# A change to a kernel

A Trainium2 kernel in raw Bass. Each change is traced through the code before it is run; then its result is given, and at the end why.

## The inputs

The reference program's inputs, by name, type and shape:

~~~text
L0_attn_x: float32 [4, 1024, 128]
L0_attn_ln1_w: float32 [128]
L0_attn_ln1_b: float32 [128]
L0_attn_ln2_w: float32 [128]
L0_attn_ln2_b: float32 [128]
L0_attn_time_decay: float32 [128]
L0_attn_time_first: float32 [128]
L0_attn_tmk: float32 [128]
L0_attn_tmv: float32 [128]
L0_attn_tmr: float32 [128]
L0_attn_att_kw: float32 [128, 128]
L0_attn_att_vw: float32 [128, 128]
L0_attn_att_rw: float32 [128, 128]
L0_attn_att_ow: float32 [128, 128]
L0_attn_f_tmk: float32 [128]
L0_attn_f_tmr: float32 [128]
L0_attn_f_kw: float32 [512, 128]
L0_attn_f_rw: float32 [128, 128]
L0_attn_f_vw: float32 [128, 512]
L0_ffn_Wr: float32 [8, 128]
L0_ffn_W1: float32 [8, 512, 128]
L0_ffn_b1: float32 [8, 512]
L0_ffn_W2: float32 [8, 128, 512]
L0_ffn_b2: float32 [8, 128]
~~~

## The kernel

This version passes the check below. Parts that the changes do not touch are left out, as marked.

~~~python
import numpy as np
import concourse.bass as bass
from concourse import mybir
from contextlib import ExitStack
P = 128
BATCH, TIME, CH = 4, 1024, 128
TOK = 512
NT = TOK // P
CHUNKS = BATCH * TIME // TOK
PAIR = TIME // TOK
EXP = 8
HID = 512
HC = HID // P
EPS = 1e-5
NEG_BIG = -1e38
MASKED = -3e38
# ... lines 17 to 31 stand in the diff
    gpsimd=("moe_added",), sync=("out_stored",),
)
def build(nc, x, vec, projs, fk, fv, wr, w1, b1, w2, b2, out):
# ... lines 35 to 37 left out
    with ctx:
        def sb(name, shape, dt=f32):
            return ctx.enter_context(nc.sbuf_tensor(name, shape, dt))
        def sem(name):
            return ctx.enter_context(nc.semaphore(name))
        vec_sb = sb("vec_sb", [P, VECTORS])
        negw = sb("negw", [P, 1])
        proj_sb = sb("proj_sb", [P, len(PROJ), P])
        fk_sb = sb("fk_sb", [P, HID])
        fv_sb = sb("fv_sb", [P, HC, P])
# ... lines 48 to 54 stand in the diff
        rank = sb("rank", [P, EXP])
        neg_half = sb("neg_half", [P, NT])
        x_tok = [sb(f"x_tok{i}", [P, NT, CH]) for i in range(2)]
        xn_tok = [sb(f"xn_tok{i}", [P, NT, CH]) for i in range(2)]
        z_tok = sb("z_tok", [P, NT, CH])
# ... lines 60 to 66 stand in the diff
        ra, rb, rz = sb("ra", [P, NT]), sb("rb", [P, NT]), sb("rz", [P, NT])
        r2 = sb("r2", [P, NT])
        lg = sb("lg", [P, NT, EXP])
# ... lines 70 to 74 left out
        f1, f2 = sb("f1", [P, NT]), sb("f2", [P, NT])
        gap, ed = sb("gap", [P, NT]), sb("ed", [P, NT])
        dn, g1, g2 = sb("dn", [P, NT]), sb("g1", [P, NT]), sb("g2", [P, NT])
# ... lines 78 to 107 stand in the diff
        Y = bank("ps_y")
        A = [bank(f"ps_a{i}") for i in range(4)]
        w_dram = nc.dram_tensor("w_scratch", [CHUNKS, EXP, TOK], f32, kind="Internal").ap()
# ... lines 111 to 119 stand in the diff
            least = n * off + k
            ahead = n if any(name in names for names in AHEAD.values()) else 0
            if isinstance(b, int):
                if PAIR * n * b + least > 0:
                    eng.wait_ge(S[name], PAIR * n * b + least + ahead)
            else:
                assert least + ahead > 0, (name, off, k)
                eng.wait_ge(S[name], b * (PAIR * n) + (least + ahead))
        def signal_ahead(eng, which):
            for name in AHEAD[which]:
                eng.sem_inc(S[name], EVENTS[name])
        def steps(eng, own):
            count = [0]
            def step(ins):
                count[0] += 1
                ins.then_inc(own, 1)
                return count[0]
            def after(n):
                eng.wait_ge(own, n)
# ... lines 139 to 144 left out
        def schedule(eng, slot, restart=None):
# ... lines 146 to 155 left out
            last = CHUNKS // PAIR - 1
# ... lines 157 to 159 left out
        def has(b, off):
            return not isinstance(b, int) or 0 <= PAIR * b + off < CHUNKS
        def bcast(t):
            return t[:].rearrange("p (n o) -> p n o", o=1).to_broadcast([P, NT, EXP])
        block = ctx.enter_context(nc.Block())
        @block.sync
        def _(sp):
            signal_ahead(sp, "sync")
# ... lines 168 to 202 stand in the diff
        def _(pe):
            def split_mm(dst, w_h, w_l, a_h, a_l):
                nc.tensor.matmul(dst, w_h, a_h, start=True, stop=False)
                nc.tensor.matmul(dst, w_h, a_l, start=False, stop=False)
                return nc.tensor.matmul(dst, w_l, a_h, start=False, stop=True)
            def up(b, off, e):
# ... lines 209 to 215 stand in the diff
                        until(pe, "gelu_done", b, off - 1, (31, 32, 30)[i])
                    cols = slice(m * P, (m + 1) * P)
                    split_mm(H[i % 3][:], w1_hi[:, e, cols], w1_lo[:, e, cols], x_hi[off % 2][:],
                             x_lo[off % 2][:]).then_inc(S["up_done"], 1)
# ... lines 220 to 228 stand in the diff
                    last = nc.tensor.transpose(dst[:, n * P:(n + 1) * P], src(n), ident[:])
                last.then_inc(S[name], 1)
            def front(b, off):
                until(pe, "norm1", b, off, 1)
                until(pe, "fin_ready", b, off - 2, 1)
# ... lines 234 to 240 stand in the diff
                                    wr_hi[:], wr_lo[:])
                last.then_inc(S["logit_ps"], 1)
            def turn_w(b, off):
                until(pe, "w_ready", b, off, 1)
                for n in range(NT):
# ... lines 246 to 256 stand in the diff
                    nc.tensor.matmul(A[0][:], proj_sb[:, 0, :], xk[:], start=True, stop=True).then_inc(S["k_ps"], 1)
                    until(pe, "relu_done", b, off - 1, HC)
                    nc.tensor.matmul(A[1][:], proj_sb[:, 1, :], xv[:], start=True, stop=True).then_inc(S["v_ps"], 1)
                    if has(b, off + 1):
                        front(b, off + 1)
                if e == 1:
                    until(pe, "k_sb", b, off, 1)
                    nc.tensor.matmul(A[0][:], proj_sb[:, 2, :], xr[:], start=True, stop=True).then_inc(S["r_ps"], 1)
# ... lines 265 to 280 stand in the diff
                    last.then_inc(S["o_ps"], 1)
                if e == 5:
                    until(pe, "norm2", b, off, 1)
                    until(pe, "out_ready", b, off - 1, 1)
                    turn(A[3], lambda n: z2_tok[:, n, :], "h2T_ps")
                if e == 6:
                    until(pe, "mix2", b, off, 1)
                    until(pe, "rt_ready", b, off, 1)
                    nc.tensor.matmul(A[0][:], proj_sb[:, 4, :], xr2[:], start=True, stop=True).then_inc(S["fr_ps"], 1)
                    for j in range(HC):
# ... lines 291 to 300 left out
                        nc.tensor.matmul(A[(1, 2, 3, 1)[j]][:], fk_sb[:, j * P:(j + 1) * P], xk2[:],
                                         start=True, stop=True).then_inc(S["fk_ps"], 1)
                if e == 7:
                    until(pe, "relu_done", b, off, 2)
                    for j in range(HC):
                        until(pe, "kk_ready", b, off, j + 1)
# ... lines 307 to 320 stand in the diff
            turn(A[3], lambda n: fin[:, n * P:(n + 1) * P], "fin_ps")
        @block.scalar
        def _(act):
# ... lines 324 to 338 stand in the diff
                    until(act, name, b, off - 1, 1)
                    nc.scalar.activation(h[1][:, 0:1], h[0][:, TOK:TOK + 1], ACT.Copy)
# ... lines 341 to 346 stand in the diff
                until(act, "ed_arg", b, off, 1)
                nc.scalar.activation(ed[:], gap[:], ACT.Exp).then_inc(S["ed_ready"], 1)
            def take_w(b, off):
                until(act, "wT_ps", b, off, 1)
                until(act, "w_stored", b, off - 1, 16)
                nc.scalar.activation(wT[:], A[1][0:EXP, :], ACT.Copy).then_inc(S["wT_sb"], 1)
            def slot(b, off, e):
# ... lines 354 to 357 left out
                if e == 0:
                    until(act, "k_ps", b, off, 1)
                    until(act, "rw_ready", b, off - 1, 1)
                    nc.scalar.activation(kT[:], A[0][:], ACT.Copy).then_inc(S["k_sb"], 1)
                    until(act, "v_ps", b, off, 1)
                    nc.scalar.activation(vT[:], A[1][:], ACT.Copy).then_inc(S["v_sb"], 1)
                    if has(b, off + 1):
                        front(b, off + 1)
                if e == 2:
                    until(act, "args_ready", b, off, 1)
                    until(act, "r_ps", b, off, 1)
                    nc.scalar.activation(rt[:], A[0][:], ACT.Tanh, scale=0.5).then_inc(S["rt_ready"], 1)
                    nc.scalar.activation(ex[:], ex[:], ACT.Exp).then_inc(S["exp_done"], 1)
# ... lines 371 to 377 left out
                if e == 6:
                    until(act, "fr_ps", b, off, 1)
                    nc.scalar.activation(th[:], A[0][:], ACT.Tanh, scale=0.5).then_inc(S["th_ready"], 1)
                    until(act, "fv_ps", b, off - 1, 1)
                    for j in range(HC + 1):
                        if j < HC:
                            until(act, "fk_ps", b, off, j + 1)
                            nc.scalar.activation(kk[:, j, :], A[(1, 2, 3, 1)[j]][:], ACT.Relu)\
                              .then_inc(S["relu_done"], 1)
                        if j > 0:
                            until(act, "relu_done", b, off, j)
                            nc.scalar.activation(kk[:, j - 1, :], kk[:, j - 1, :], ACT.Square)\
                              .then_inc(S["kk_ready"], 1)
            act.wait_ge(vec_in, 16 * 4)
# ... lines 392 to 402 stand in the diff
            V = nc.vector
            step, after, restart = steps(dve, dve_step)
            def stats(src, bn, mv, ve, name):
# ... lines 406 to 413 left out
            def normalize(dst, src, mv, r):
                for n in range(NT):
                    last = V.tensor_scalar(dst[:, n, :], src[:, n, :], mv[:, n, 0:1], r[:, n:n + 1],
                                           ALU.subtract, ALU.mult)
                return last
            def front_stats(b, off):
                until(dve, "x_loaded", b, off, 16)
                stats(x_tok[off % 2], bn1, mv1, ve1, "stat1")
            def front_norm(b, off):
                until(dve, "rstd1", b, off, 1)
                until(dve, "h2T_ps", b, off - 2, 1)
                until(dve, "zT_ps", b, off - 1, 1)
# ... lines 426 to 437 stand in the diff
                for dst, mu in outs:
                    last = V.scalar_tensor_tensor(out=dst[:], in0=diff[:], scalar=vec_sb[:, mu:mu + 1], in1=before,
                                                  op0=ALU.mult, op1=ALU.add)
                last.then_inc(S[name], 1)
            def mix1(b, off):
# ... lines 443 to 448 stand in the diff
                after(step(V.tensor_tensor(same[:], src[:], bcast(peak), ALU.is_equal)))
                after(step(V.tensor_tensor(tie_[:], same[:], rank[:].rearrange("p (o e) -> p o e", o=1)
# ... lines 451 to 453 left out
            def choose(b, off):
                until(dve, "logit_ps", b, off, 1)
                V.tensor_copy(lg[:].rearrange("p n e -> p (n e)"), A[1][:, 0:NT * EXP]).then_inc(S["logit_sb"], 1)
                until(dve, "logit_sb", b, off, 1)
# ... lines 458 to 463 stand in the diff
                until(dve, "ed_ready", b, off, 1)
                after(step(V.tensor_scalar(dn[:], ed[:], 1.0, None, ALU.add)))
# ... lines 466 to 468 left out
                after(t)
                v = step(V.tensor_tensor(wb[:], pick2[:], bcast(g2), ALU.mult))
# ... lines 471 to 488 stand in the diff
                V.tensor_tensor(ex[:, E2B, :], kT[:], now, ALU.subtract)
                after(m)
# ... lines 491 to 533 stand in the diff
                until(dve, "th_ready", b, off, 1)
                until(dve, *(("mix1", b, off + 1, 1) if has(b, off + 1) else ("mix2", b, off, 1)))
                after(step(V.scalar_tensor_tensor(out=gated[:], in0=th[:], scalar=1.0, in1=A[2][:],
# ... lines 537 to 565 stand in the diff
                    until(dve, "o_ps", b, off, 1)
                    V.tensor_tensor(x1_tok[:].rearrange("p n c -> p (n c)"), A[2][:],
# ... lines 568 to 609 stand in the diff
            finish_gate(last, 1)
            finish_out(last, 1)
        @block.gpsimd
        def _(pool):
            G = nc.gpsimd
            step, after, restart = steps(pool, pool_step)
            def add_y(b, off, e):
# ... lines 617 to 623 stand in the diff
                until(pool, "norm1", b, off - 1, 1)
                var = mv1[:, :, 1:2].rearrange("p n o -> p (n o)")
                after(step(G.tensor_tensor(ra[:], ve1[:], neg_half[:], ALU.pow)))
                after(step(G.tensor_tensor(rb[:], ra[:], ra[:], ALU.mult)))
                after(step(G.tensor_tensor(rb[:], rb[:], var, ALU.mult)))
# ... lines 629 to 635 stand in the diff
                    add_y(b, off - 1, EXP - 1)
                if e == 3:
# ... lines 638 to 649 stand in the diff
            step(G.memset(ident[:], 0.0))
            after(step(G.memset(rank[:], 0.0)))
            G.affine_select(out=ident[:], in_=ident[:], compare_op=ALU.not_equal, fill=1.0, base=0,
                            pattern=[[-1, P]], channel_multiplier=1).then_inc(const_ready, 1)
# ... lines 654 to 668 stand in the diff
           L0_attn_time_first, L0_attn_tmk, L0_attn_tmv, L0_attn_tmr, L0_attn_att_kw, L0_attn_att_vw,
           L0_attn_att_rw, L0_attn_att_ow, L0_attn_f_tmk, L0_attn_f_tmr, L0_attn_f_kw, L0_attn_f_rw,
# ... lines 671 to 673 left out
    def lay(a):
        return np.ascontiguousarray(a)
    a = np.asarray
    arrays = dict(
# ... lines 678 to 683 left out
        fk=lay(a(L0_attn_f_kw).T),
        fv=lay(a(L0_attn_f_vw).T.reshape(HC, P, CH).transpose(1, 0, 2)),
# ... lines 686 to 692 stand in the diff
    args = [nc.dram_tensor(n, v.shape, mybir.dt.from_np(v.dtype), kind="ExternalInput").ap() for n, v in arrays.items()]
    out = nc.dram_tensor("out", (BATCH * TIME, CH), mybir.dt.float32, kind="ExternalOutput").ap()
# ... lines 695 to 697 left out
~~~

## The check

Each version is built for the chip and then run in the instruction-level simulator with its race detector on. The run must end, and the outputs must be finite and agree with the reference within bounds. A version can fail by a data race, a semaphore race, a deadlock, NaN or inf, wrong values, a read of memory that it has not written, or a refusal by the build. The simulator fills memory that was never written with NaN and refuses most reads of bytes that still belong to an earlier tile.

## Change 1, to the kernel above

~~~diff
--- before.py
+++ after.py
@@ -17,15 +17,24 @@
 (LN1_W, LN1_B, LN2_W, LN2_B, DECAY, FIRST, TMK, TMV, TMR, F_TMK, F_TMR) = range(11)
 VECTORS = 11
 PROJ = ("k", "v", "r", "o", "fr")
+PAIRS = HC // 2
+BY_VECTOR = [[True, True], [True, True], [True, False], [True, False], [True, False], [True, False],
+             [True, True], [True, True]]
+VECTOR_PAIRS = sum(map(sum, BY_VECTOR))
+def pair_count(e, j):
+    flat = [v for row in BY_VECTOR for v in row]
+    n = e * PAIRS + j
+    return sum(v == flat[n] for v in flat[:n + 1])
 EVENTS = dict(
     up_done=EXP * HC, y_done=EXP, k_ps=1, v_ps=1, r_ps=1, xnT_ps=1, zT_ps=1, logit_ps=1, wT_ps=1,
     o_ps=1, h2T_ps=1, fr_ps=1, fk_ps=HC, fv_ps=1, fin_ps=1,
     gelu_done=EXP * HC, k_sb=1, v_sb=1, h1_ready=1, exp_done=1, rt_ready=1, ed_ready=1, wT_sb=1,
-    h2_ready=1, th_ready=1, relu_done=HC, kk_ready=HC,
-    y_taken=EXP, xsplit=2, stat1=1, norm1=1, mix1=1, args_ready=1, logit_sb=1, ed_arg=1, w_ready=1,
-    rw_ready=1, x1_ready=1, stat2=1, norm2=1, mix2=1, fin_ready=1, out_ready=1,
-    moe_added=EXP - 1, rstd1=1, rstd2=1, n2_ready=1, xs_ready=1,
-    x_loaded=16, w_stored=16, w_spread=16, out_stored=16,
+    h2_ready=1, th_ready=1, x_hi_ready=1, act_hi=EXP * PAIRS - VECTOR_PAIRS, relu_done=HC, kk_ready=HC,
+    y_taken=EXP, xsplit=1, dve_lo=VECTOR_PAIRS, stat1=1, norm1=1, mix1=1, args_ready=1, logit_sb=1, ed_arg=1, w_ready=1,
+    rw_ready=1, bb_ready=1, x1_ready=1, stat2=1, norm2=1, mix2=1, fin_ready=1, out_ready=1,
+    moe_added=EXP - 1, rstd1=1, rstd2=1, n2_ready=1, den_ready=1, xs_ready=1,
+    pool_hi=VECTOR_PAIRS, pool_lo=EXP * PAIRS - VECTOR_PAIRS,
+    x_loaded=16, w_stored=16, w_spread_a=16, w_spread_b=16, out_stored=16,
 )
 AHEAD = dict(
     tensor=("fin_ps", "fk_ps", "fv_ps", "o_ps"), vector=("fin_ready", "mix2", "out_ready"),
@@ -48,7 +57,7 @@
         wr_sb = sb("wr_sb", [P, EXP])
         wr_hi, wr_lo = sb("wr_hi", [P, EXP], f32r), sb("wr_lo", [P, EXP], f32r)
         w1_hi, w1_lo = sb("w1_hi", [P, EXP, HID], f32r), sb("w1_lo", [P, EXP, HID], f32r)
-        w2_sb = sb("w2_sb", [P, EXP, HC, P])
+        w2_hi, w2_lo = sb("w2_hi", [P, EXP, HID], f32r), sb("w2_lo", [P, EXP, HID], f32r)
         b1_sb = sb("b1_sb", [P, EXP, HC])
         b2_sb = sb("b2_sb", [P, EXP])
         ident = sb("ident", [P, P])
@@ -60,7 +69,6 @@
         x1_tok = sb("x1_tok", [P, NT, CH])
         z2_tok = z_tok
         xs_tok = sb("xs_tok", [P, NT, CH])
-        out_sb = sb("out_sb", [P, NT, CH])
         bn1, bn2 = sb("bn1", [P, NT, 6]), sb("bn2", [P, NT, 6])
         mv1, mv2 = sb("mv1", [P, NT, 2]), sb("mv2", [P, NT, 2])
         ve1, ve2 = sb("ve1", [P, NT]), sb("ve2", [P, NT])
@@ -78,30 +86,27 @@
         wa, wb = sb("wa", [P, NT, EXP]), sb("wb", [P, NT, EXP])
         w_tok = sb("w_tok", [P, NT, EXP])
         wT = sb("wT", [EXP, TOK])
-        w_bc = [sb(f"w_bc{i}", [P, EXP, TOK]) for i in range(2)]
-        w1_raw = w_bc[1]
+        w_bc = sb("w_bc", [P, EXP, TOK])
         x_hi = [sb(f"x_hi{i}", [P, TOK], f32r) for i in range(2)]
         x_lo = [sb(f"x_lo{i}", [P, TOK], f32r) for i in range(2)]
         h1 = [sb(f"h1_{i}", [P, 1 + TOK]) for i in range(2)]
         h2 = [sb(f"h2_{i}", [P, 1 + TOK]) for i in range(2)]
         dif = sb("dif", [P, TOK])
         xk, xv, xr = (sb(n, [P, TOK]) for n in ("xk", "xv", "xr"))
-        xk2, xr2 = sb("xk2", [P, TOK]), sb("xr2", [P, TOK])
+        xk2, xr2 = xk, xr
         kT, vT = sb("kT", [P, TOK]), sb("vT", [P, TOK])
         rt = kT
-        pp = [sb(f"pp{i}", [P, 1 + TOK]) for i in range(2)]
-        aa = [sb(f"aa{i}", [P, 1 + TOK]) for i in range(2)]
-        bb = [sb(f"bb{i}", [P, 1 + TOK]) for i in range(2)]
+        pp, aa, bb = (sb(n, [P, 1 + TOK]) for n in ("pp", "aa", "bb"))
         ex = sb("ex", [P, 4, TOK])
         E1B, E2B, E1, E2 = range(4)
         n2, num, den, rw = (sb(n, [P, TOK]) for n in ("n2", "num", "den", "rw"))
-        e2v, pm = rw, num
-        th = sb("th", [P, TOK])
-        kk = sb("kk", [P, HC, TOK])
-        g = sb("g", [P, 2, HC, TOK])
+        e2v, th, pm, fin = rw, n2, n2, num
+        kk = ex
+        g_raw = sb("g_raw", [P, HC, TOK])
+        g_hi, g_lo = sb("g_hi", [P, 2, HC, TOK], f32r), sb("g_lo", [P, 2, HC, TOK], f32r)
         y_w = sb("y_w", [P, 2, TOK])
-        moe = sb("moe", [P, 2, TOK])
-        gated, fin = dif, sb("fin", [P, TOK])
+        moe = sb("moe", [P, TOK])
+        gated = dif
         def bank(name):
             return ctx.enter_context(nc.psum_tensor(name, [P, TOK], f32))
         H = [bank(f"ps_h{i}") for i in range(3)]
@@ -111,9 +116,16 @@
         x_t = x.rearrange("(q n p) c -> q p n c", n=NT, p=P)
         out_t = out.rearrange("(q n p) c -> q p n c", n=NT, p=P)
         S = {name: sem(name) for name in EVENTS}
-        x_in, vec_in, w1_in, late_in = sem("x_in"), sem("vec_in"), [sem(f"w1_in{e}") for e in range(EXP)], sem("late_in")
-        const_ready, w1_split, dve_const, negw_ready = sem("const_ready"), sem("w1_split"), sem("dve_const"), sem("negw_ready")
-        w1_hi_ready = sem("w1_hi_ready")
+        vec_in, late_in = sem("vec_in"), sem("late_in")
+        const_ready, dve_const, negw_ready = sem("const_ready"), sem("dve_const"), sem("negw_ready")
+        wr_rounded, wr_split = sem("wr_rounded"), sem("wr_split")
+        UNITS = 2 * EXP
+        unit_in = [sem(f"unit_in{u}") for u in range(UNITS)]
+        unit_rounded, unit_split = sem("unit_rounded"), sem("unit_split")
+        def unit_raw(u):
+            return ex[:, u % 12, :] if u % 12 < 4 else w_bc[:, u - 4, :]
+        def unit_part(u, w1_part, w2_part):
+            return (w2_part if u % 2 else w1_part)[:, u // 2, :]
         dve_step, pool_step, act_step = sem("dve_step"), sem("pool_step"), sem("act_step")
         def until(eng, name, b, off, k):
             n = EVENTS[name]
@@ -168,35 +180,50 @@
             sp.dma_start(x_tok[0][:], x_t[0]).then_inc(S["x_loaded"], 16)
             sp.dma_start(vec_sb[:], vec).then_inc(vec_in, 16)
             sp.dma_start(wr_sb[:], wr).then_inc(vec_in, 16)
-            sp.dma_start(b1_sb[:], b1).then_inc(vec_in, 16)
-            sp.dma_start(b2_sb[:], b2).then_inc(vec_in, 16)
-            for e in range(EXP):
-                sp.dma_start(w1_raw[:, e, :], w1[:, e, :]).then_inc(w1_in[e], 16)
-            def spread(q):
+            def load_unit(u):
+                sp.dma_start(unit_raw(u), unit_part(u, w1, w2)).then_inc(unit_in[u], 16)
+            def spread(q, half):
+                name = ("w_spread_a", "w_spread_b")[half]
+                until(sp, "y_taken", 0, q - 1, EXP // 2 * (half + 1))
+                es = slice(half * EXP // 2, (half + 1) * EXP // 2)
+                sp.dma_start(w_bc[:, es, :], w_dram[q:q + 1, es, :].to_broadcast([P, EXP // 2, TOK]))\
+                  .then_inc(S[name], 16)
+            def keep_w(q):
                 until(sp, "wT_sb", 0, q, 1)
                 sp.dma_start(w_dram[q], wT[:]).then_inc(S["w_stored"], 16)
                 until(sp, "w_stored", 0, q, 16)
-                until(sp, "y_taken", 0, q - 2, EXP)
-                if q == 1:
-                    sp.wait_ge(w1_split, EXP + 1)
-                sp.dma_start(w_bc[q % 2][:], w_dram[q:q + 1].to_broadcast([P, EXP, TOK]))\
-                  .then_inc(S["w_spread"], 16)
             def load(q):
                 until(sp, "xs_ready", 0, q - 2, 1)
                 until(sp, "x_loaded", 0, q - 1, 16)
                 sp.dma_start(x_tok[q % 2][:], x_t[q]).then_inc(S["x_loaded"], 16)
             def store(q):
                 until(sp, "out_ready", 0, q, 1)
-                sp.dma_start(out_t[q], out_sb[:]).then_inc(S["out_stored"], 16)
+                sp.dma_start(out_t[q], xs_tok[:]).then_inc(S["out_stored"], 16)
+            for u in range(2):
+                load_unit(u)
+            sp.dma_start(b1_sb[:], b1).then_inc(vec_in, 16)
+            sp.dma_start(b2_sb[:], b2).then_inc(vec_in, 16)
+            for u in range(2, 12):
+                load_unit(u)
             load(1)
-            spread(0)
+            for u in range(12, UNITS):
+                sp.wait_ge(unit_split, u - 12 + 1)
+                load_unit(u)
+            keep_w(0)
+            sp.wait_ge(unit_split, 8)
+            spread(0, 0)
+            sp.wait_ge(unit_split, 12)
+            spread(0, 1)
             for q in range(CHUNKS):
                 if q > 0:
                     store(q - 1)
                 if q + 1 < CHUNKS:
-                    spread(q + 1)
+                    keep_w(q + 1)
+                    spread(q + 1, 0)
                 if q + 2 < CHUNKS:
                     load(q + 2)
+                if q + 1 < CHUNKS:
+                    spread(q + 1, 1)
             store(CHUNKS - 1)
             until(sp, "out_stored", 0, CHUNKS - 1, 16)
         @block.tensor
@@ -209,7 +236,7 @@
                 for m in range(HC):
                     i = HC * e + m
                     if i == 0:
-                        until(pe, "xsplit", b, off, 2)
+                        until(pe, "xsplit", b, off, 1)
                     if i >= 3:
                         until(pe, "gelu_done", b, off, i - 2)
                     else:
@@ -220,9 +247,13 @@
             def down(b, off, e):
                 until(pe, "y_taken", b, off, e)
                 for m in range(HC):
-                    until(pe, "gelu_done", b, off, HC * e + m + 1)
-                    last = nc.tensor.matmul(Y[:], w2_sb[:, e, m, :], g[:, e % 2, m, :],
-                                            start=(m == 0), stop=(m == HC - 1))
+                    if m % 2 == 0:
+                        j = m // 2
+                        until(pe, "dve_lo" if BY_VECTOR[e][j] else "pool_lo", b, off, pair_count(e, j))
+                    w_h, w_l = (t[:, e, m * P:(m + 1) * P] for t in (w2_hi, w2_lo))
+                    nc.tensor.matmul(Y[:], w_h, g_hi[:, e % 2, m, :], start=(m == 0), stop=False)
+                    nc.tensor.matmul(Y[:], w_h, g_lo[:, e % 2, m, :], start=False, stop=False)
+                    last = nc.tensor.matmul(Y[:], w_l, g_hi[:, e % 2, m, :], start=False, stop=(m == HC - 1))
                 last.then_inc(S["y_done"], 1)
             def turn(dst, src, name):
                 for n in range(NT):
@@ -234,7 +265,7 @@
                 turn(A[2], lambda n: xn_tok[off % 2][:, n, :], "xnT_ps")
                 turn(A[3], lambda n: z_tok[:, n, :], "zT_ps")
             def router(b, off):
-                until(pe, "xsplit", b, off, 2)
+                until(pe, "xsplit", b, off, 1)
                 for n in range(NT):
                     cols = slice(n * P, (n + 1) * P)
                     last = split_mm(A[1][:, n * EXP:(n + 1) * EXP], x_hi[off % 2][:, cols], x_lo[off % 2][:, cols],
@@ -246,11 +277,25 @@
                     last = nc.tensor.transpose(A[1][0:EXP, n * P:(n + 1) * P], w_tok[:, n, :], ident[:])
                 last.then_inc(S["wT_ps"], 1)
             def slot(b, off, e):
+                first = isinstance(b, int) and PAIR * b + off == 0 and e < 2
+                if first:
+                    pe.wait_ge(unit_split, 2 * (e + 1) + 1)
                 if e + 1 < EXP:
                     up(b, off, e + 1)
                 elif has(b, off + 1):
                     up(b, off + 1, 0)
+                if e == 1 and not (isinstance(b, int) and PAIR * b + off == 0):
+                    if has(b, off + 1):
+                        until(pe, "h1_ready", b, off + 1, 1)
+                    until(pe, "fin_ready", b, off - 1, 1)
+                    turn(A[3], lambda n: fin[:, n * P:(n + 1) * P], "fin_ps")
+                if first:
+                    pe.wait_ge(unit_split, 2 * e + 2)
                 down(b, off, e)
+                if first and e == 0:
+                    pe.wait_ge(late_in, 16 * 3)
+                if first and e == 1:
+                    pe.wait_ge(unit_split, UNITS)
                 if e == 0:
                     until(pe, "mix1", b, off, 1)
                     until(pe, "th_ready", b, off - 1, 1)
@@ -265,16 +310,12 @@
                     if has(b, off + 1):
                         until(pe, "v_sb", b, off, 1)
                         router(b, off + 1)
-                        until(pe, "h1_ready", b, off + 1, 1)
-                    if not (isinstance(b, int) and PAIR * b + off == 0):
-                        until(pe, "fin_ready", b, off - 1, 1)
-                        turn(A[3], lambda n: fin[:, n * P:(n + 1) * P], "fin_ps")
                 if e == 3 and has(b, off + 1):
                     turn_w(b, off + 1)
                 if e == 4:
                     until(pe, "rw_ready", b, off, 1)
                     if has(b, off + 1):
-                        until(pe, "xsplit", b, off + 1, 2)
+                        until(pe, "xsplit", b, off + 1, 1)
                     for n in range(NT):
                         last = nc.tensor.matmul(A[2][:, n * P:(n + 1) * P], rw[:, n * P:(n + 1) * P], proj_sb[:, 3, :],
                                                 start=True, stop=True)
@@ -307,14 +348,13 @@
                         last = nc.tensor.matmul(A[2][:], fv_sb[:, j, :], kk[:, j, :], start=(j == 0), stop=(j == HC - 1))
                     last.then_inc(S["fv_ps"], 1)
             signal_ahead(pe, "tensor")
-            pe.wait_ge(const_ready, 4)
+            pe.wait_ge(const_ready, 2)
             front(0, 0)
-            pe.wait_ge(w1_split, 1)
+            pe.wait_ge(unit_split, 1)
+            up(0, 0, 0)
+            pe.wait_ge(wr_split, 1)
             router(0, 0)
             turn_w(0, 0)
-            pe.wait_ge(w1_split, EXP + 1)
-            up(0, 0, 0)
-            pe.wait_ge(late_in, 16 * 4)
             schedule(pe, slot)
             last = CHUNKS // PAIR - 1
             until(pe, "fin_ready", last, 1, 1)
@@ -324,15 +364,25 @@
             act.dma_start(proj_sb[:], projs).then_inc(late_in, 16)
             act.dma_start(fk_sb[:], fk).then_inc(late_in, 16)
             act.dma_start(fv_sb[:], fv).then_inc(late_in, 16)
-            act.dma_start(w2_sb[:], w2).then_inc(late_in, 16)
             def gelu(b, off, e):
+                def round_pair(j):
+                    until(act, "gelu_done", b, off, HC * e + 2 * j + 2)
+                    until(act, "y_done", b, off, e - 1)
+                    nc.scalar.activation(g_hi[:, e % 2, 2 * j:2 * j + 2, :], g_raw[:, 2 * j:2 * j + 2, :], ACT.Copy)\
+                      .then_inc(S["act_hi"], 1)
                 for m in range(HC):
                     i = HC * e + m
+                    if m % 2 == 0:
+                        before, j = (e - 1) % EXP, m // 2
+                        until(act, "dve_lo" if BY_VECTOR[before][j] else "pool_lo", b, off if e else off - 1,
+                              pair_count(before, j))
                     until(act, "up_done", b, off, i + 1)
-                    if m == 0:
-                        until(act, "y_done", b, off, e - 1)
-                    nc.scalar.activation(g[:, e % 2, m, :], H[i % 3][:], ACT.Gelu,
+                    nc.scalar.activation(g_raw[:, m, :], H[i % 3][:], ACT.Gelu,
                                          bias=b1_sb[:, e, m:m + 1]).then_inc(S["gelu_done"], 1)
+                    if m == 2 and not BY_VECTOR[e][0]:
+                        round_pair(0)
+                if not BY_VECTOR[e][1]:
+                    round_pair(1)
             def scaled(b, off, h, src, w_col, b_col, name, freed):
                 until(act, freed, b, off - 1, 1)
                 if off % 2 == 1:
@@ -341,6 +391,9 @@
                 nc.scalar.activation(h[off % 2][:, 1:1 + TOK], src, ACT.Identity, bias=vec_sb[:, b_col:b_col + 1],
                                      scale=vec_sb[:, w_col:w_col + 1]).then_inc(S[name], 1)
             def front(b, off):
+                until(act, "xnT_ps", b, off, 1)
+                until(act, "up_done", b, off - 2, EXP * HC)
+                nc.scalar.activation(x_hi[off % 2][:], A[2][:], ACT.Copy).then_inc(S["x_hi_ready"], 1)
                 until(act, "zT_ps", b, off, 1)
                 scaled(b, off, h1, A[3][:], LN1_W, LN1_B, "h1_ready", "mix1")
             def exp_gap(b, off):
@@ -392,11 +445,11 @@
             nc.scalar.activation(negw[:], vec_sb[:, DECAY:DECAY + 1], ACT.Exp).then_inc(act_step, 1)
             act.wait_ge(act_step, 1)
             nc.scalar.activation(negw[:], negw[:], ACT.Copy, scale=-1.0).then_inc(negw_ready, 1)
-            act.wait_ge(dve_const, 5)
+            act.wait_ge(dve_const, 2)
             front(0, 0)
+            gelu(0, 0, 0)
             exp_gap(0, 0)
             take_w(0, 0)
-            gelu(0, 0, 0)
             schedule(act, slot)
         @block.vector
         def _(dve):
@@ -426,12 +479,16 @@
                 normalize(xn_tok[off % 2], x_tok[off % 2], mv1, ra)
                 normalize(z_tok, x_tok[off % 2], mv1, rz).then_inc(S["norm1"], 1)
             def split_x(b, off):
-                until(dve, "xnT_ps", b, off, 1)
-                until(dve, "up_done", b, off - 2, EXP * HC)
-                V.tensor_copy(x_hi[off % 2][:], A[2][:]).then_inc(S["xsplit"], 1)
-                until(dve, "xsplit", b, off, 1)
+                until(dve, "x_hi_ready", b, off, 1)
                 V.tensor_tensor(x_lo[off % 2][:], A[2][:], x_hi[off % 2][:].bitcast(f32), ALU.subtract)\
                  .then_inc(S["xsplit"], 1)
+            def split_g(b, off, e, j):
+                if not BY_VECTOR[e][j]:
+                    return
+                until(dve, "pool_hi", b, off, pair_count(e, j))
+                part = slice(2 * j, 2 * j + 2)
+                V.tensor_tensor(g_lo[:, e % 2, part, :], g_raw[:, part, :], g_hi[:, e % 2, part, :].bitcast(f32),
+                                ALU.subtract).then_inc(S["dve_lo"], 1)
             def mixes(h, diff, outs, name):
                 now, before = h[:, 1:1 + TOK], h[:, 0:TOK]
                 after(step(V.tensor_tensor(diff[:], now, before, ALU.subtract)))
@@ -443,6 +500,7 @@
                 until(dve, "h1_ready", b, off, 1)
                 until(dve, "r_ps", b, off - 1, 1)
                 until(dve, "mix2", b, off - 1, 1)
+                until(dve, "fk_ps", b, off - 1, HC)
                 mixes(h1[off % 2], dif, ((xk, TMK), (xv, TMV), (xr, TMR)), "mix1")
             def first_best(src, peak, same, tie_, f, pick):
                 after(step(V.tensor_reduce(out=peak[:], in_=src[:], op=ALU.max, axis=AX.X)))
@@ -458,6 +516,7 @@
                 first_best(lg, m1, eq, tie, f1, pick1)
                 after(step(V.scalar_tensor_tensor(out=lg2[:], in0=pick1[:], scalar=MASKED, in1=lg[:],
                                                   op0=ALU.mult, op1=ALU.add)))
+            def choose_second(b, off):
                 first_best(lg2, m2, eq2, tie2, f2, pick2)
                 V.tensor_tensor(gap[:], m2[:], m1[:], ALU.subtract).then_inc(S["ed_arg"], 1)
             def weigh(b, off):
@@ -471,18 +530,19 @@
                 after(v)
                 until(dve, "wT_ps", b, off - 1, 1)
                 V.tensor_tensor(w_tok[:], wa[:], wb[:], ALU.add).then_inc(S["w_ready"], 1)
+            half_step = [0]
+            def state_max(b, off):
+                until(dve, "k_sb", b, off, 1)
+                until(dve, "rw_ready", b, off - 1, 1)
+                for t, start in ((pp, NEG_BIG), (aa, 0.0), (bb, 0.0)):
+                    s = step(V.tensor_copy(t[:, 0:1], t[:, TOK:TOK + 1]) if off % 2 else V.memset(t[:, 0:1], start))
+                after(s)
+                half_step[0] = step(V.tensor_tensor_scan(
+                    pp[:, 1:1 + TOK], negw[:, 0:1].to_broadcast([P, TOK]), kT[:], pp[:, 0:1], ALU.add, ALU.max))
             def state_args(b, off):
-                i = off % 2
-                before, now = pp[i][:, 0:TOK], pp[i][:, 1:1 + TOK]
+                before, now = pp[:, 0:TOK], pp[:, 1:1 + TOK]
                 u = vec_sb[:, FIRST:FIRST + 1]
-                until(dve, "k_sb", b, off, 1)
-                if i:
-                    step(V.tensor_copy(pp[1][:, 0:1], pp[0][:, TOK:TOK + 1]))
-                    step(V.tensor_copy(aa[1][:, 0:1], aa[0][:, TOK:TOK + 1]))
-                    after(step(V.tensor_copy(bb[1][:, 0:1], bb[0][:, TOK:TOK + 1])))
-                s = step(V.tensor_tensor_scan(now, negw[:, 0:1].to_broadcast([P, TOK]), kT[:], pp[i][:, 0:1],
-                                              ALU.add, ALU.max))
-                after(s)
+                after(half_step[0])
                 m = step(V.scalar_tensor_tensor(out=pm[:], in0=kT[:], scalar=u, in1=before, op0=ALU.add, op1=ALU.max))
                 V.scalar_tensor_tensor(out=ex[:, E1B, :], in0=before, scalar=negw[:, 0:1], in1=now,
                                        op0=ALU.add, op1=ALU.subtract)
@@ -491,43 +551,44 @@
                 V.tensor_tensor(ex[:, E1, :], before, pm[:], ALU.subtract)
                 V.scalar_tensor_tensor(out=ex[:, E2, :], in0=kT[:], scalar=u, in1=pm[:],
                                        op0=ALU.add, op1=ALU.subtract).then_inc(S["args_ready"], 1)
-            sums_step = [0]
-            def scan_sums(b, off):
-                i = off % 2
+            def scan_weights(b, off):
                 until(dve, "exp_done", b, off, 1)
                 until(dve, "v_sb", b, off, 1)
                 until(dve, "o_ps", b, off - 1, 1)
-                t = step(V.tensor_tensor(e2v[:], ex[:, E2B, :], vT[:], ALU.mult))
-                u = step(V.tensor_tensor_scan(bb[i][:, 1:1 + TOK], ex[:, E1B, :], ex[:, E2B, :], bb[i][:, 0:1],
-                                              ALU.mult, ALU.add))
-                after(t)
-                v = step(V.tensor_tensor_scan(aa[i][:, 1:1 + TOK], ex[:, E1B, :], e2v[:], aa[i][:, 0:1],
-                                              ALU.mult, ALU.add))
-                after(u)
-                w = step(V.tensor_tensor(den[:], ex[:, E1, :], bb[i][:, 0:TOK], ALU.mult))
-                after(v)
-                step(V.tensor_tensor(num[:], ex[:, E1, :], aa[i][:, 0:TOK], ALU.mult))
-                after(w)
-                sums_step[0] = step(V.tensor_tensor(den[:], den[:], ex[:, E2, :], ALU.add))
+                V.tensor_tensor_scan(bb[:, 1:1 + TOK], ex[:, E1B, :], ex[:, E2B, :], bb[:, 0:1],
+                                     ALU.mult, ALU.add).then_inc(S["bb_ready"], 1)
+                half_step[0] = step(V.tensor_tensor(e2v[:], ex[:, E2B, :], vT[:], ALU.mult))
+            def scan_values(b, off):
+                after(half_step[0])
+                after(step(V.tensor_tensor_scan(aa[:, 1:1 + TOK], ex[:, E1B, :], e2v[:], aa[:, 0:1],
+                                                ALU.mult, ALU.add)))
+                half_step[0] = step(V.tensor_tensor(num[:], ex[:, E1, :], aa[:, 0:TOK], ALU.mult))
+            HALVES = (slice(0, TOK // 2), slice(TOK // 2, TOK))
             def receptance(b, off):
                 until(dve, "rt_ready", b, off, 1)
                 until(dve, "n2_ready", b, off, 1)
-                after(sums_step[0])
-                after(step(V.tensor_tensor(num[:], num[:], n2[:], ALU.add)))
-                t = step(V.scalar_tensor_tensor(out=num[:], in0=rt[:], scalar=1.0, in1=num[:],
-                                                op0=ALU.add, op1=ALU.mult))
-                after(step(V.reciprocal(den[:], den[:])))
-                V.scalar_tensor_tensor(out=rw[:], in0=num[:], scalar=0.5, in1=den[:], op0=ALU.mult, op1=ALU.mult).then_inc(S["rw_ready"], 1)
+                after(half_step[0])
+                t = step(V.tensor_tensor(num[:], num[:], n2[:], ALU.add))
+                until(dve, "den_ready", b, off, 1)
+                step(V.reciprocal(den[:, HALVES[0]], den[:, HALVES[0]]))
+                after(t)
+                half_step[0] = step(V.scalar_tensor_tensor(out=num[:], in0=rt[:], scalar=1.0, in1=num[:],
+                                                           op0=ALU.add, op1=ALU.mult))
+            def receptance_rest(b, off):
+                t = step(V.reciprocal(den[:, HALVES[1]], den[:, HALVES[1]]))
+                after(t)
+                V.scalar_tensor_tensor(out=rw[:], in0=num[:], scalar=0.5, in1=den[:], op0=ALU.mult, op1=ALU.mult)\
+                 .then_inc(S["rw_ready"], 1)
             def take_y(b, off, e):
-                if e == 0:
-                    until(dve, "w_spread", b, off, 16)
+                if e % (EXP // 2) == 0:
+                    until(dve, ("w_spread_a", "w_spread_b")[e // (EXP // 2)], b, off, 16)
                 until(dve, "y_done", b, off, e + 1)
                 if e == 2:
                     until(dve, "moe_added", b, off - 1, EXP - 1)
                 if e >= 3:
                     until(dve, "moe_added", b, off, e - 2)
-                dst = moe[:, off % 2, :] if e == 0 else y_w[:, e % 2, :]
-                V.scalar_tensor_tensor(out=dst, in0=Y[:], scalar=b2_sb[:, e:e + 1], in1=w_bc[off % 2][:, e, :],
+                dst = moe[:] if e == 0 else y_w[:, e % 2, :]
+                V.scalar_tensor_tensor(out=dst, in0=Y[:], scalar=b2_sb[:, e:e + 1], in1=w_bc[:, e, :],
                                        op0=ALU.add, op1=ALU.mult).then_inc(S["y_taken"], 1)
             def finish_gate(b, off):
                 until(dve, "fv_ps", b, off, 1)
@@ -537,29 +598,29 @@
                                                   op0=ALU.add, op1=ALU.mult)))
                 until(dve, "moe_added", b, off, EXP - 1)
                 until(dve, "fin_ps", b, off - 1, 1)
-                V.scalar_tensor_tensor(out=fin[:], in0=gated[:], scalar=0.5, in1=moe[:, off % 2, :],
+                V.scalar_tensor_tensor(out=fin[:], in0=gated[:], scalar=0.5, in1=moe[:],
                                        op0=ALU.mult, op1=ALU.add).then_inc(S["fin_ready"], 1)
             def finish_out(b, off):
                 until(dve, "fin_ps", b, off, 1)
                 until(dve, "xs_ready", b, off, 1)
-                until(dve, "out_stored", b, off - 1, 16)
-                V.tensor_tensor(out_sb[:].rearrange("p n c -> p (n c)"), A[3][:],
+                V.tensor_tensor(xs_tok[:].rearrange("p n c -> p (n c)"), A[3][:],
                                 xs_tok[:].rearrange("p n c -> p (n c)"), ALU.add).then_inc(S["out_ready"], 1)
             def slot(b, off, e):
                 first = isinstance(b, int) and PAIR * b + off == 0
+                ahead = has(b, off + 1)
+                nxt = (b, off, e + 1) if e + 1 < EXP else (b, off + 1, 0) if ahead else None
                 if e == 0 and not first:
                     finish_gate(b, off - 1)
                 if e == 1:
-                    if has(b, off + 1):
+                    if ahead:
                         split_x(b, off + 1)
-                    state_args(b, off)
-                if e == 2:
-                    if has(b, off + 1):
-                        choose(b, off + 1)
+                    state_max(b, off)
+                if e == 2 and ahead:
+                    choose(b, off + 1)
                 if e == 3:
-                    if has(b, off + 1):
+                    if ahead:
                         weigh(b, off + 1)
-                    scan_sums(b, off)
+                    scan_weights(b, off)
                 if e == 4:
                     receptance(b, off)
                 if e == 5:
@@ -568,42 +629,67 @@
                                     xn_tok[off % 2][:].rearrange("p n c -> p (n c)"), ALU.add).then_inc(S["x1_ready"], 1)
                     until(dve, "x1_ready", b, off, 1)
                     stats(x1_tok, bn2, mv2, ve2, "stat2")
+                if e == 6:
+                    until(dve, "h2_ready", b, off, 1)
+                    until(dve, "r_ps", b, off, 1)
+                    until(dve, "fin_ready", b, off - 1, 1)
+                    mixes(h2[off % 2], dif, ((xr2, F_TMR), (xk2, F_TMK)), "mix2")
+                if e == 7 and ahead:
+                    mix1(b, off + 1)
+                if nxt:
+                    split_g(*nxt, 0)
+                if e == 1:
+                    state_args(b, off)
+                if e == 2 and ahead:
+                    choose_second(b, off + 1)
+                if e == 3:
+                    scan_values(b, off)
+                if e == 4:
+                    receptance_rest(b, off)
+                if e == 5:
                     until(dve, "rstd2", b, off, 1)
-                    if has(b, off + 1):
+                    if ahead:
                         until(dve, "zT_ps", b, off + 1, 1)
                     normalize(z2_tok, x1_tok, mv2, r2).then_inc(S["norm2"], 1)
-                if e == 6:
-                    until(dve, "h2_ready", b, off, 1)
-                    until(dve, "fk_ps", b, off - 1, HC)
-                    until(dve, "fin_ready", b, off - 1, 1)
-                    mixes(h2[off % 2], dif, ((xr2, F_TMR), (xk2, F_TMK)), "mix2")
-                    if has(b, off + 1):
-                        mix1(b, off + 1)
+                if e == 6 and has(b, off + 2):
+                    front_stats(b, off + 2)
                 if e == 7 and has(b, off + 2):
-                    front_stats(b, off + 2)
                     front_norm(b, off + 2)
-                take_y(b, off, e)
+                if nxt:
+                    split_g(*nxt, 1)
                 if e == 1 and not first:
                     finish_out(b, off - 1)
+                take_y(b, off, e)
+            def split_unit(u):
+                dve.wait_ge(unit_rounded, u + 1)
+                V.tensor_tensor(unit_part(u, w1_lo, w2_lo), unit_raw(u), unit_part(u, w1_hi, w2_hi).bitcast(f32),
+                                ALU.subtract).then_inc(unit_split, 1)
             signal_ahead(dve, "vector")
-            for t in (h1[0], h2[0], aa[0], bb[0]):
+            for t in (h1[0], h2[0]):
                 V.memset(t[:, 0:1], 0.0).then_inc(dve_const, 1)
-            V.memset(pp[0][:, 0:1], NEG_BIG).then_inc(dve_const, 1)
-            dve.wait_ge(dve_const, 5)
             front_stats(0, 0)
+            dve.wait_ge(wr_rounded, 1)
+            V.tensor_tensor(wr_lo[:], wr_sb[:], wr_hi[:].bitcast(f32), ALU.subtract).then_inc(wr_split, 1)
             front_norm(0, 0)
-            dve.wait_ge(w1_hi_ready, 1)
-            V.tensor_tensor(wr_lo[:], wr_sb[:], wr_hi[:].bitcast(f32), ALU.subtract).then_inc(w1_split, 1)
+            split_unit(0)
             split_x(0, 0)
+            split_unit(1)
             choose(0, 0)
+            choose_second(0, 0)
+            split_unit(2)
+            split_unit(3)
             weigh(0, 0)
-            for e in range(EXP):
-                dve.wait_ge(w1_hi_ready, e + 2)
-                V.tensor_tensor(w1_lo[:, e, :], w1_raw[:, e, :], w1_hi[:, e, :].bitcast(f32), ALU.subtract)\
-                 .then_inc(w1_split, 1)
+            split_g(0, 0, 0, 0)
+            split_g(0, 0, 0, 1)
+            for u in range(4, 8):
+                split_unit(u)
             mix1(0, 0)
+            for u in range(8, 12):
+                split_unit(u)
             front_stats(0, 1)
             front_norm(0, 1)
+            for u in range(12, UNITS):
+                split_unit(u)
             dve.wait_ge(negw_ready, 1)
             schedule(dve, slot, restart)
             last = CHUNKS // PAIR - 1
@@ -617,7 +703,7 @@
                 until(pool, "y_taken", b, off, e + 1)
                 if e > 1:
                     until(pool, "moe_added", b, off, e - 1)
-                G.tensor_tensor(moe[:, off % 2, :], moe[:, off % 2, :], y_w[:, e % 2, :], ALU.add)\
+                G.tensor_tensor(moe[:], moe[:], y_w[:, e % 2, :], ALU.add)\
                  .then_inc(S["moe_added"], 1)
             def roots1(b, off):
                 until(pool, "stat1", b, off, 1)
@@ -629,7 +715,20 @@
                 after(step(G.tensor_scalar(rb[:], rb[:], EPS, None, ALU.add)))
                 after(step(G.tensor_tensor(rb[:], rb[:], neg_half[:], ALU.pow)))
                 G.tensor_tensor(rz[:], ra[:], rb[:], ALU.mult).then_inc(S["rstd1"], 1)
+            def round_g(b, off, e, j):
+                part = slice(2 * j, 2 * j + 2)
+                if BY_VECTOR[e][j]:
+                    pool.wait_ge(const_ready, 2)
+                    until(pool, "gelu_done", b, off, HC * e + 2 * j + 2)
+                    until(pool, "y_done", b, off, e - 1)
+                    G.tensor_scalar(g_hi[:, e % 2, part, :], g_raw[:, part, :], 1.0, None, ALU.mult)\
+                     .then_inc(S["pool_hi"], 1)
+                else:
+                    until(pool, "act_hi", b, off, pair_count(e, j))
+                    G.tensor_tensor(g_lo[:, e % 2, part, :], g_raw[:, part, :], g_hi[:, e % 2, part, :].bitcast(f32),
+                                    ALU.subtract).then_inc(S["pool_lo"], 1)
             def slot(b, off, e):
+                nxt = (b, off, e + 1) if e + 1 < EXP else (b, off + 1, 0) if has(b, off + 1) else None
                 if e >= 2:
                     add_y(b, off, e - 1)
                 elif e == 0 and not (isinstance(b, int) and PAIR * b + off == 0):
@@ -638,12 +737,21 @@
                     until(pool, "exp_done", b, off, 1)
                     until(pool, "v_sb", b, off, 1)
                     G.tensor_tensor(n2[:], ex[:, E2, :], vT[:], ALU.mult).then_inc(S["n2_ready"], 1)
+                if nxt:
+                    round_g(*nxt, 0)
+                if e == 3:
+                    until(pool, "bb_ready", b, off, 1)
+                    after(step(G.tensor_tensor(den[:], ex[:, E1, :], bb[:, 0:TOK], ALU.mult)))
+                    G.tensor_tensor(den[:], den[:], ex[:, E2, :], ALU.add).then_inc(S["den_ready"], 1)
                 if e == 5:
                     until(pool, "stat2", b, off, 1)
                     G.tensor_tensor(r2[:], ve2[:], neg_half[:], ALU.pow).then_inc(S["rstd2"], 1)
-                    until(pool, "out_ready", b, off - 1, 1)
+                if nxt:
+                    round_g(*nxt, 1)
+                if e == 5:
+                    until(pool, "out_stored", b, off - 1, 16)
                     G.tensor_tensor(xs_tok[:], x_tok[off % 2][:], x1_tok[:], ALU.add).then_inc(S["xs_ready"], 1)
-                if e == 7 and has(b, off + 2):
+                if e == 6 and has(b, off + 2):
                     roots1(b, off + 2)
             signal_ahead(pool, "gpsimd")
             t = step(G.memset(neg_half[:], -0.5))
@@ -654,15 +762,18 @@
             for e in range(EXP):
                 last = G.memset(rank[:, e:e + 1], float(EXP - e))
             last.then_inc(const_ready, 1)
-            pool.wait_ge(const_ready, 2)
+            pool.wait_ge(vec_in, 16 * 2)
+            G.tensor_scalar(wr_hi[:], wr_sb[:], 1.0, None, ALU.mult).then_inc(wr_rounded, 1)
             roots1(0, 0)
-            pool.wait_ge(vec_in, 16 * 4)
-            G.tensor_scalar(wr_hi[:], wr_sb[:], 1.0, None, ALU.mult).then_inc(w1_hi_ready, 1)
-            pool.sem_inc(const_ready, 2)
-            for e in range(EXP):
-                pool.wait_ge(w1_in[e], 16)
-                G.tensor_scalar(w1_hi[:, e, :], w1_raw[:, e, :], 1.0, None, ALU.mult).then_inc(w1_hi_ready, 1)
-            roots1(0, 1)
+            for u in range(UNITS):
+                if u == 4:
+                    round_g(0, 0, 0, 0)
+                    round_g(0, 0, 0, 1)
+                pool.wait_ge(unit_in[u], 16)
+                G.tensor_scalar(unit_part(u, w1_hi, w2_hi), unit_raw(u), 1.0, None, ALU.mult)\
+                 .then_inc(unit_rounded, 1)
+                if u == 9:
+                    roots1(0, 1)
             schedule(pool, slot, restart)
             add_y(CHUNKS // PAIR - 1, 1, EXP - 1)
 def kernel(L0_attn_x, L0_attn_ln1_w, L0_attn_ln1_b, L0_attn_ln2_w, L0_attn_ln2_b, L0_attn_time_decay,
@@ -686,7 +797,7 @@
         wr=lay(a(L0_ffn_Wr).T),
         w1=lay(a(L0_ffn_W1).transpose(2, 0, 1)),
         b1=lay(a(L0_ffn_b1).reshape(EXP, HC, P).transpose(2, 0, 1)),
-        w2=lay(a(L0_ffn_W2).transpose(0, 2, 1).reshape(EXP, HC, P, CH).transpose(2, 0, 1, 3)),
+        w2=lay(a(L0_ffn_W2).transpose(0, 2, 1).reshape(EXP, HC, P, CH).transpose(2, 0, 1, 3).reshape(P, EXP, HID)),
         b2=lay(a(L0_ffn_b2).T),
     )
     nc = bacc.Bacc("TRN2", target_bir_lowering=False, num_devices=1)
~~~

### Trace

1. Diff in order.
 - Constants: PAIRS=2, BY_VECTOR, pair_count. EVENTS gains x_hi_ready, act_hi, dve_lo, bb_ready, den_ready, pool_hi, pool_lo and w_spread_a/b; xsplit becomes 1.
 - Buffers: w2_hi/w2_lo, g_raw, g_hi/g_lo are added. out_sb and one w_bc go. pp/aa/bb and moe become single. Aliases: xk2/xr2 on xk/xr, kk on ex, th on n2, fin on num.
 - Start-up semaphores: unit_in[16], unit_rounded, unit_split, wr_rounded, wr_split. Raw units are staged in ex and w_bc.
 - Sync queue: unit loads, half spreads, stores from xs_tok.
 - Tensor queue: three-term down, fin turn moved ahead of down at e == 1, new prologue order.
 - Scalar queue: x_hi, rounding of g pairs, gelu(0,0,0) earlier.
 - Vector queue: split_g, state_max/state_args, scan halves, split_unit prologue.
 - Pool queue: round_g, den, unit rounding with roots1(0, 1) inside.
 - Host: w2 reshaped to [P, EXP, HID].

2. Space. Per partition, about 74 KiB goes: w2_sb 16, one w_bc 16, g 16, kk 8, pp/aa/bb copies 6, xk2/xr2 4, and out_sb, th, moe half, fin 2 each. About 72 KiB comes: w2 pair 32, g_hi/g_lo 32, g_raw 8. The total does not grow.

3. Counts. BY_VECTOR holds 2+2+1+1+1+1+2+2 = 12 True entries, so dve_lo and pool_hi are 12 per chunk, and act_hi and pool_lo are 4. pair_count(2,0) = 5 and pair_count(2,1) = 1. These agree with the one increment per pair in round_g, round_pair and split_g.

4. Unit staging. Units 0 to 3 use ex[:,0..3], 4 to 11 use w_bc[:,0..7], and 12 to 15 use ex again. SP waits `unit_split, u - 12 + 1`, that is 1 to 4, before reloading ex. spread(0,0) waits for 8 and overwrites w_bc 0..3 (units 4 to 7); spread(0,1) waits for 12. The last reader of each region is named by its wait.

5. Does the tensor prologue start? front(0,0) needs const_ready 2, rank and ident both counting one. up(0,0,0) needs unit_split 1 and xsplit 1. The vector queue issues front_stats, wr_lo, front_norm, split_unit(0), split_x. Pool rounds wr, runs roots1(0,0) on stat1 = 1, then rounds unit 0. x_hi comes from the scalar engine after xnT_ps. Each of these has its producer earlier on its own queue.

6. Pool at u == 4: round_g(0,0,0,0) waits gelu_done 2 and the next waits 4. gelu(0,0,0) follows front(0,0) on the scalar queue, its dve_lo/pool_lo waits for the previous chunk being non-positive and skipped. The tensor engine's up needs only H turnover. Units 0 to 3 are already rounded, so the vector queue passes split_unit(3), weigh and both split_g calls. This part moves.

7. Next, Pool for u = 4 to 9. Each iteration waits unit_in[u] and increments unit_rounded; after u = 9 it stands at 10. Then `if u == 9: roots1(0, 1)` runs. Its first line is `until(pool, "stat1", b, off, 1)`. With n = 1, b = 0, off = 1, least = 2; stat1 is in no AHEAD tuple, so the wait is stat1 >= 2.

8. Who raises stat1 to 2? front_stats(0, 0) gives the first. The second is front_stats(0, 1), and in the vector prologue it stands after `for u in range(8, 12): split_unit(u)`. split_unit begins with `dve.wait_ge(unit_rounded, u + 1)`. For u = 8 the wait is 9, for u = 9 it is 10, both met; for u = 10 it is 11.

9. Can unit_rounded reach 11 otherwise? Its only increment is Pool's loop body, and the eleventh is at u = 10, after roots1(0, 1) returns. Could a second stat1 come from elsewhere? The only calls naming stat1 are in front_stats, and the others are in slots run after the prologue. So the Pool queue waits for stat1 = 2 while the vector queue waits for unit_rounded = 11. Each producer stands behind the other's wait. The removed code called roots1(0, 1) after the whole rounding loop, and the vector queue split all eight w1 blocks before front_stats(0, 1), so that pair closed.

10. Does the order within the engines soften this? The Trainium skill's overview page describes separate instruction streams that synchronize only through semaphores; a semaphore wait at the head of a stream holds what follows in it. Nothing after the wait can supply the missing increment.

11. Remaining places, briefly. fin now shares num and pm. The vector queue's state_args writes pm at e == 1 after split_g for expert 2, while the tensor engine reads fin in its turn after up of expert 2. The wait on pool_hi 5 implies only gelu_done 10 of that chunk, and the fin_ps wait is in finish_out, later on the queue. On the printed lines that pm write is not ordered after the transposes of fin, so this is a possible race from chunk 1 on. It lies after the prologue and is never reached.

12. kk on ex: the relu writes at e == 6 follow fr_ps, which follows mix2, which follows receptance with its den_ready and n2_ready waits. The next chunk's ex writes follow finish_gate's fv_ps wait. That alias holds.

13. Weighing. The cycle between roots1(0, 1) at u == 9 and split_unit(10) exists on every schedule and comes in start-up, before the fin/pm overlap can occur. The forecast is that the run stops with Pool on stat1 and the vector queue on unit_rounded.

Verdict before the run: it deadlocks (chance of passing: 2 in 100).

### Result

The version failed with a semaphore race.

~~~text
SemaphoreRace: Pool (I-3502) waits for semaphore $160 vec_in >= 32, which can be met by SP (I-54) (incremented it to 16), SP (I-55) (incremented it to 32) and also by SP (I-58) (incremented it to 48), SP (I-59) (incremented it to 64): on hardware the wait may pass after either.
~~~

## Trying a fix

Pool (I-3502) waits for vec_in >= 32. SP raises it from four loads: vec and wr (I-54, I-55), then b1 and b2 (I-58, I-59), to 64. The bias loads are ordered neither after Pool's wait nor after the increments it counts, so any two completions can satisfy it before wr_sb lands. The change set this off by turning `pool.wait_ge(vec_in, 16 * 4)` into `16 * 2`. A separate semaphore for b1 and b2 makes 32 the full count; waiting for 64 would also work but would tie wr rounding to the biases again. The scalar queue must then wait for both. Two further faults are mended: step 9's cycle, by moving roots1(0, 1) to u == 11, and step 11's overwrite of fin by pm, by a fin_ps wait.

~~~diff
--- before.py
+++ after.py
@@ -117,5 +117,5 @@
         out_t = out.rearrange("(q n p) c -> q p n c", n=NT, p=P)
         S = {name: sem(name) for name in EVENTS}
-        vec_in, late_in = sem("vec_in"), sem("late_in")
+        vec_in, bias_in, late_in = sem("vec_in"), sem("bias_in"), sem("late_in")
         const_ready, dve_const, negw_ready = sem("const_ready"), sem("dve_const"), sem("negw_ready")
         wr_rounded, wr_split = sem("wr_rounded"), sem("wr_split")
@@ -202,6 +202,6 @@
             for u in range(2):
                 load_unit(u)
-            sp.dma_start(b1_sb[:], b1).then_inc(vec_in, 16)
-            sp.dma_start(b2_sb[:], b2).then_inc(vec_in, 16)
+            sp.dma_start(b1_sb[:], b1).then_inc(bias_in, 16)
+            sp.dma_start(b2_sb[:], b2).then_inc(bias_in, 16)
             for u in range(2, 12):
                 load_unit(u)
@@ -442,5 +442,6 @@
                             nc.scalar.activation(kk[:, j - 1, :], kk[:, j - 1, :], ACT.Square)\
                               .then_inc(S["kk_ready"], 1)
-            act.wait_ge(vec_in, 16 * 4)
+            act.wait_ge(vec_in, 16 * 2)
+            act.wait_ge(bias_in, 16 * 2)
             nc.scalar.activation(negw[:], vec_sb[:, DECAY:DECAY + 1], ACT.Exp).then_inc(act_step, 1)
             act.wait_ge(act_step, 1)
@@ -543,4 +544,5 @@
                 before, now = pp[:, 0:TOK], pp[:, 1:1 + TOK]
                 u = vec_sb[:, FIRST:FIRST + 1]
+                until(dve, "fin_ps", b, off - 1, 1)
                 after(half_step[0])
                 m = step(V.scalar_tensor_tensor(out=pm[:], in0=kT[:], scalar=u, in1=before, op0=ALU.add, op1=ALU.max))
@@ -773,5 +775,5 @@
                 G.tensor_scalar(unit_part(u, w1_hi, w2_hi), unit_raw(u), 1.0, None, ALU.mult)\
                  .then_inc(unit_rounded, 1)
-                if u == 9:
+                if u == 11:
                     roots1(0, 1)
             schedule(pool, slot, restart)
~~~

Each load semaphore now reaches exactly the count its waiters ask for. After u = 11 unit_rounded is 12, so the vector queue can pass split_unit(11) and raise stat1 to 2. The fin_ps wait follows finish_gate, and the turn needs only up for expert 2 and h1_ready, so no cycle shows; in chunk 0 the ahead signal meets it. One semaphore is added. The many new aliases and left-out queue lines keep some risk of another hidden race. Chance of passing: 77 in 100.

The patched version failed with a data race.

~~~text
RaceCondition: Single-core race (core 0)
WRITE(moe) without proper synchronization with prior op READ(moe) which is DVE instruction #177, but this WRITE is only synchronized with DVE instructions through #176.
Prior Instruction I-2918 : DVE TensorScalarPtr wait:S[fin_ps]>=R[DVE_tmp_2740] out=[dt.float32@num_set:[[512, 128], [1, 512]]] in=[dt.float32@dif_set:[[512, 128], [1, 512]], 0.5, dt.float32@moe_set:[[512, 128], [1, 512]]] op0=AluOpType.mult reverse0=False op1=AluOpType.add reverse1=False apply_transpose=False is_tensor_scalar_addr=False is_scalar_tensor_tensor=True is_tensor_tensor_scan=False negate_second_output=False  update:S[fin_ready]++1
[cut]
~~~

### A second try, on top of the first

The semaphore race is gone, and another fault that it hid now shows. The printed part is cut, so the WRITE's instruction is not named. READ(moe), I-2918, is DVE #177: finish_gate's last instruction, which reads moe_set into fin, num_set, and raises fin_ready. In slot e == 0 finish_gate handles chunk q - 1, then take_y(b, off, 0) overwrites moe. Its waits, y_done for down(0), w_spread_a and those in split_g, do not depend on that fin_ready, so it is synchronized only through #176, the gated step that after() waits for. The change set this off by folding the two halves moe[:, off % 2, :] into one moe[:]. The repair must order take_y's first write after the previous chunk's fin_ready. A wait before take_y does so and keeps the single buffer.

~~~diff
--- before.py
+++ after.py
@@ -586,4 +586,6 @@
                     until(dve, ("w_spread_a", "w_spread_b")[e // (EXP // 2)], b, off, 16)
                 until(dve, "y_done", b, off, e + 1)
+                if e == 0:
+                    until(dve, "fin_ready", b, off - 1, 1)
                 if e == 2:
                     until(dve, "moe_added", b, off - 1, EXP - 1)
~~~

The awaited increment comes from finish_gate earlier in the same slot, and chunk 0 has the ahead signal, so no cycle or new count arises. Other same-engine overwrites recounted: pp and aa by rw_ready, dif by mix1, mix2 or fin_ready, num by fv_ps or fin_ps, y_w by moe_added; each has a wait. No space is added. The remaining risk is one more uncovered reuse among the many folded buffers or in left-out lines. Chance of passing: 76 in 100.

The patched version passed the check.

The pass confirms the patched version as a whole; no run tested a hunk of the first try alone, and it was not run on a chip. The separate count and the moe wait cure both reported faults. "step 11's overwrite of fin by pm" is false: pm is n2, so the fin_ps wait in `state_args` adds unneeded order. On the printed lines it can go, since `finish_out` already waits before num is rewritten. The tries also say that the ahead signal meets the two new waits in chunk 0. There b is the integer 0 and the counts come to 0, so `until` emits neither wait.

## Why change 1 failed

First fault: the DMA page of the Trainium skill says that DMA engines finish independently, that completion is not FIFO per issuing engine, and that two DMAs in flight on one semaphore can fill each other's count. It reports stale data on trn2. Before the change Pool demanded the full total, so no subset could meet the wait. A chip could compute the router weights from a `wr_sb` not fully landed; that is not run.

Second fault: a buffer may be rewritten by a compute instruction only after its last reader is known to have completed, and the check asks this of two compute instructions of the vector queue too; issue order does not satisfy it. Before the change `take_y` wrote the other half of moe. By the time a half came round again, the wait for fin_ready in slot e == 6 had covered its reader. With one half, that wait comes six slots after the write. Whether a chip would lose data there was not run.

The trace in hindsight. Step 5 went wrong on the first fault. "Pool rounds wr, runs roots1(0,0) on stat1 = 1" passes over the new line `pool.wait_ge(vec_in, 16 * 2)`, and no step counted the increments on `vec_in`. Four times 16 against a wait of 32 was there to be counted.

Step 1 lists moe as made single, but no step traced its reuse, so the second fault was missed too.

The deadlock of steps 7 to 9 holds on the printed lines. Pool reaches it only after the reported wait, and neither message mentions it. The patched version removes it by moving `roots1(0, 1)` to u == 11, where unit_rounded already stands at 12. Step 13 ranked it first only because the earlier wait was missed.

Step 11 misread `e2v, th, pm, fin = rw, n2, n2, num`: pm is n2, not num, so the suspected race does not exist, and the first try took the misreading over. fin shares only num, next written at e == 3 in `scan_values`, after `finish_out` has waited on fin_ps.

To carry over. When a change lowers a wait on a semaphore fed by several DMAs, add up every increment except those ordered after the wait or after the increments that it counts: a wait below that total names no particular DMA. Either wait for the full total, or give the DMAs needed early a semaphore that the later ones do not raise. When a change folds two buffers into one, find the wait that covers the last reader before the first new write, on the same queue too.
